# Rebuilding the destination inputs (`leadx`, `xs`) on GpSimd for layers 1 and 2, and new places for those two pieces in the vector engine's schedule

A Trainium2 kernel in raw Bass, reviewed for correctness before it was run.

## The reference

~~~python
import numpy as np
import jax
import jax.numpy as jnp
def _softmax(x, axis=-1):
    return jax.nn.softmax(x, axis=axis)
def _gelu(x):
    return jax.nn.gelu(x, approximate=True)
def _silu(x):
    return jax.nn.silu(x)
def _sigmoid(x):
    return jax.nn.sigmoid(x)
def _layernorm(x, axis=-1, eps=1e-05):
    m = jnp.mean(x, axis=axis, keepdims=True)
    v = jnp.var(x, axis=axis, keepdims=True)
    return (x - m) / jnp.sqrt(v + eps)
def _scatter_add(tgt, idx, src, axis=0):
    return tgt.at[idx].add(src)
def _segment_sum(src, seg, n):
    return jax.ops.segment_sum(src, seg, n)
kernel_name = 'mk_gnn_resnorm_d2_gnn_r32_285f93'
def setup_inputs(seed: int=0):
    np.random.seed(seed)
    _w = jnp.asarray
    def _rec_inputs():
        import jax
        import jax.numpy as jnp
        _gk = jax.random.key(seed)
        x = -0.0005121 + 1.001 * jax.random.normal(jax.random.fold_in(_gk, 1), (50000, 64), jnp.float32)
        src = jax.random.randint(jax.random.fold_in(_gk, 2), (50000,), 0, 50000, jnp.int32)
        dst = jax.random.randint(jax.random.fold_in(_gk, 3), (50000,), 0, 50000, jnp.int32)
        _o = jnp.argsort(dst, stable=True)
        src = src[_o]
        dst = dst[_o]
        edge_attr_64 = -9.77346e-05 + 0.999888 * jax.random.normal(jax.random.fold_in(_gk, 12), (50000, 64), jnp.float32)
        return (x, src, dst, edge_attr_64)
    x, src, dst, edge_attr_64 = _rec_inputs()
    def _L0_gnn_setup():
        import jax, jax.numpy as jnp
        import numpy as np
        N = 50000
        E = 25000
        D = 64
        L = 3
        LN_EPS = 1e-05
        def _transformer_conv(x, src, dst, edge_attr, Wq, bq, Wk, bk, Wv, bv, We, Ws, bs):
            q = x @ Wq + bq
            k = x @ Wk + bk
            v = x @ Wv + bv
            e = edge_attr @ We
            kj = k[src] + e
            alpha = jnp.sum(q[dst] * kj, axis=-1) / jnp.sqrt(jnp.float32(D))
            amax = jax.ops.segment_max(alpha, dst, num_segments=N)
            p = jnp.exp(alpha - amax[dst])
            denom = jax.ops.segment_sum(p, dst, num_segments=N)
            w = p / denom[dst]
            msg = (v[src] + e) * w[:, None]
            agg = jax.ops.segment_sum(msg, dst, num_segments=N)
            return agg + x @ Ws + bs
        def _layer_norm(x, gamma, beta):
            mu = jnp.mean(x, axis=-1, keepdims=True)
            var = jnp.mean(jnp.square(x - mu), axis=-1, keepdims=True)
            return (x - mu) * jax.lax.rsqrt(var + LN_EPS) * gamma + beta
        key = jax.random.key(seed)
        ks = jax.random.split(key, 16)
        s = 1.0 / np.sqrt(D)
        node_attr = jax.random.normal(ks[0], (N, D), dtype=jnp.float32)
        edge_attr = jax.random.normal(ks[1], (E, D), dtype=jnp.float32)
        edge_index = jax.random.randint(ks[2], (2, E), 0, N, dtype=jnp.int32)
        mk = lambda k: jax.random.normal(k, (L, D, D), dtype=jnp.float32) * s
        return {'node_attr': node_attr, 'edge_index': edge_index, 'edge_attr': edge_attr, 'Wq': mk(ks[3]), 'bq': jnp.zeros((L, D), jnp.float32), 'Wk': mk(ks[4]), 'bk': jnp.zeros((L, D), jnp.float32), 'Wv': mk(ks[5]), 'bv': jnp.zeros((L, D), jnp.float32), 'We': mk(ks[6]), 'Ws': mk(ks[7]), 'bs': jnp.zeros((L, D), jnp.float32), 'ln_gamma': jnp.ones((L - 1, D), jnp.float32), 'ln_beta': jnp.zeros((L - 1, D), jnp.float32)}
    _L0_gnn_all = _L0_gnn_setup()
    _L0_gnn_in = {k: v for k, v in _L0_gnn_all.items() if k in ('Wq', 'bq', 'Wk', 'bk', 'Wv', 'bv', 'We', 'Ws', 'bs', 'ln_gamma', 'ln_beta')}
    del _L0_gnn_all
    def _L1_gnn_setup():
        import jax, jax.numpy as jnp
        import numpy as np
        N_NODES = 50000
        N_EDGES = 25000
        DIM = 64
        N_HEADS = 4
        def _scatter_softmax(scores, dst, n_nodes):
            m = jax.ops.segment_max(scores, dst, num_segments=n_nodes)
            m = jnp.maximum(m, jnp.float32(-1000000000.0))
            ex = jnp.exp(scores - m[dst])
            denom = jax.ops.segment_sum(ex, dst, num_segments=n_nodes)
            return ex / (denom[dst] + 1e-09)
        key = jax.random.key(seed)
        ks = jax.random.split(key, 7)
        x = jax.random.normal(ks[0], (N_NODES, DIM), dtype=jnp.float32)
        Wq = jax.random.normal(ks[1], (DIM, DIM), dtype=jnp.float32) / np.sqrt(DIM)
        Wk = jax.random.normal(ks[2], (DIM, DIM), dtype=jnp.float32) / np.sqrt(DIM)
        Wv = jax.random.normal(ks[3], (DIM, DIM), dtype=jnp.float32) / np.sqrt(DIM)
        Wo = jax.random.normal(ks[4], (DIM, DIM), dtype=jnp.float32) / np.sqrt(DIM)
        src = jax.random.randint(ks[5], (N_EDGES,), 0, N_NODES, dtype=jnp.int32)
        dst = jax.random.randint(ks[6], (N_EDGES,), 0, N_NODES, dtype=jnp.int32)
        return {'x': x, 'Wq': Wq, 'Wk': Wk, 'Wv': Wv, 'Wo': Wo, 'src': src, 'dst': dst}
    _L1_gnn_all = _L1_gnn_setup()
    _L1_gnn_in = {k: v for k, v in _L1_gnn_all.items() if k in ('Wq', 'Wk', 'Wv', 'Wo')}
    del _L1_gnn_all
    return {'x': x, 'src': src, 'dst': dst, 'edge_attr_64': edge_attr_64, 'L0_gnn_Wq': _L0_gnn_in['Wq'], 'L0_gnn_bq': _L0_gnn_in['bq'], 'L0_gnn_Wk': _L0_gnn_in['Wk'], 'L0_gnn_bk': _L0_gnn_in['bk'], 'L0_gnn_Wv': _L0_gnn_in['Wv'], 'L0_gnn_bv': _L0_gnn_in['bv'], 'L0_gnn_We': _L0_gnn_in['We'], 'L0_gnn_Ws': _L0_gnn_in['Ws'], 'L0_gnn_bs': _L0_gnn_in['bs'], 'L0_gnn_ln_gamma': _L0_gnn_in['ln_gamma'], 'L0_gnn_ln_beta': _L0_gnn_in['ln_beta'], 'L1_gnn_Wq': _L1_gnn_in['Wq'], 'L1_gnn_Wk': _L1_gnn_in['Wk'], 'L1_gnn_Wv': _L1_gnn_in['Wv'], 'L1_gnn_Wo': _L1_gnn_in['Wo']}
def reference(x, src, dst, edge_attr_64, L0_gnn_Wq, L0_gnn_bq, L0_gnn_Wk, L0_gnn_bk, L0_gnn_Wv, L0_gnn_bv, L0_gnn_We, L0_gnn_Ws, L0_gnn_bs, L0_gnn_ln_gamma, L0_gnn_ln_beta, L1_gnn_Wq, L1_gnn_Wk, L1_gnn_Wv, L1_gnn_Wo):
    import jax
    import jax.numpy as jnp
    def _L0_gnn_ref(node_attr, edge_index, edge_attr, Wq, bq, Wk, bk, Wv, bv, We, Ws, bs, ln_gamma, ln_beta):
        import jax, jax.numpy as jnp
        import numpy as np
        N = 50000
        E = 25000
        D = 64
        L = 3
        LN_EPS = 1e-05
        def _transformer_conv(x, src, dst, edge_attr, Wq, bq, Wk, bk, Wv, bv, We, Ws, bs):
            q = x @ Wq + bq
            k = x @ Wk + bk
            v = x @ Wv + bv
            e = edge_attr @ We
            kj = k[src] + e
            alpha = jnp.sum(q[dst] * kj, axis=-1) / jnp.sqrt(jnp.float32(D))
            amax = jax.ops.segment_max(alpha, dst, num_segments=N)
            p = jnp.exp(alpha - amax[dst])
            denom = jax.ops.segment_sum(p, dst, num_segments=N)
            w = p / denom[dst]
            msg = (v[src] + e) * w[:, None]
            agg = jax.ops.segment_sum(msg, dst, num_segments=N)
            return agg + x @ Ws + bs
        def _layer_norm(x, gamma, beta):
            mu = jnp.mean(x, axis=-1, keepdims=True)
            var = jnp.mean(jnp.square(x - mu), axis=-1, keepdims=True)
            return (x - mu) * jax.lax.rsqrt(var + LN_EPS) * gamma + beta
        src, dst = (edge_index[0], edge_index[1])
        x = node_attr
        for i in range(L):
            x = _transformer_conv(x, src, dst, edge_attr, Wq[i], bq[i], Wk[i], bk[i], Wv[i], bv[i], We[i], Ws[i], bs[i])
            x = jax.nn.relu(x)
            if i < L - 1:
                x = _layer_norm(x, ln_gamma[i], ln_beta[i])
        return jax.nn.log_softmax(x, axis=1)
    def _L1_gnn_ref(x, Wq, Wk, Wv, Wo, src, dst):
        import jax, jax.numpy as jnp
        import numpy as np
        N_NODES = 50000
        N_EDGES = 25000
        DIM = 64
        N_HEADS = 4
        def _scatter_softmax(scores, dst, n_nodes):
            m = jax.ops.segment_max(scores, dst, num_segments=n_nodes)
            m = jnp.maximum(m, jnp.float32(-1000000000.0))
            ex = jnp.exp(scores - m[dst])
            denom = jax.ops.segment_sum(ex, dst, num_segments=n_nodes)
            return ex / (denom[dst] + 1e-09)
        N, D = x.shape
        H = N_HEADS
        Dh = D // H
        q = (x @ Wq).reshape(N, H, Dh)
        k = (x @ Wk).reshape(N, H, Dh)
        v = (x @ Wv).reshape(N, H, Dh)
        scores = jnp.einsum('ehd,ehd->eh', q[dst], k[src]) / jnp.sqrt(jnp.float32(Dh))
        alpha = _scatter_softmax(scores, dst, N)
        agg = jax.ops.segment_sum(alpha[:, :, None] * v[src], dst, num_segments=N)
        return agg.reshape(N, D) @ Wo
    edge_index = jnp.stack([src, dst])
    x = _layernorm(x + _L0_gnn_ref(x, edge_index, edge_attr_64, L0_gnn_Wq, L0_gnn_bq, L0_gnn_Wk, L0_gnn_bk, L0_gnn_Wv, L0_gnn_bv, L0_gnn_We, L0_gnn_Ws, L0_gnn_bs, L0_gnn_ln_gamma, L0_gnn_ln_beta), axis=-1)
    x = _layernorm(x + _L1_gnn_ref(x, L1_gnn_Wq, L1_gnn_Wk, L1_gnn_Wv, L1_gnn_Wo, src, dst), axis=-1)
    return x
_drawn_inputs = setup_inputs
def setup_inputs(seed=0):
    import zlib
    import numpy as np
    out = dict(_drawn_inputs(seed))
    spreads = {'L0_gnn_bq': (0.0, 0.1),
     'L0_gnn_bk': (0.0, 0.1),
     'L0_gnn_bv': (0.0, 0.1),
     'L0_gnn_bs': (0.0, 0.1),
     'L0_gnn_ln_gamma': (1.0, 0.2),
     'L0_gnn_ln_beta': (0.0, 0.1)}
    factors = {}
    for name, (base, spread) in spreads.items():
        noise = np.random.default_rng([zlib.crc32(name.encode()), seed]).standard_normal(out[name].shape)
        drawn = base * np.exp(spread * noise) if base else spread * noise
        out[name] = jnp.asarray(drawn.astype(out[name].dtype))
    for name, factor in factors.items():
        out[name] = (out[name] * factor).astype(out[name].dtype)
    return out
~~~

## The kernel before

This version passed the check below.

Parts that the change does not touch are left out, as marked.

~~~python
from contextlib import ExitStack
import concourse.bass as bass
from concourse import mybir
F32 = mybir.dt.float32
BF16 = mybir.dt.bfloat16
I32 = mybir.dt.int32
ALU = mybir.AluOpType
ACT = mybir.ActivationFunctionType
AX = mybir.AxisListType
P = 128
D = 64
C = 4
MAPC = 14
NODEC = 8
GROUP = 4
SPLIT = 112
NEVER = -1.0e30
SKIP = 1 << 20
HEADW = 16
LAYERS = (0, 1, 2, 3)
class Half:
    def __init__(self, i, par):
        self.i, self.par = i, par
        self.k = 2 * i + par
    def plus(self, off):
        n = self.par + off
        return Half(self.i + n // 2, n % 2)
    def exists(self, halves):
        return not isinstance(self.k, int) or 0 <= self.k < halves
    def cols(self):
        return bass.ds(self.k * C, C)
class Signal:
    def __init__(self, sem, halves, step=1, layers=LAYERS):
        self.sem, self.halves, self.step, self.layers = sem, halves, step, layers
    def at(self, layer, k, n=None):
        before = self.halves * sum(x < layer for x in self.layers)
        return k * self.step + (before * self.step + (self.step if n is None else n))
# ... lines 38 to 50 left out
def run(eng, halves, step, lo, hi):
# ... lines 52 to 57 left out
    for s in range(2 * stop, hi + 1):
        step(Half(s // 2, s % 2))
def stage(fn, h, off, halves):
    h = h.plus(off)
    if h.exists(halves):
        fn(h)
def gnn_kernel(nc, x, src, dst, edge_attr, Wq, bq, Wk, bk, Wv, bv, We, Ws, bs, gamma, beta, Wq1, Wk1, Wv1, Wo1, out):
    N, E = x.shape[0], src.shape[0]
    COLS = -(-E // (P * 2 * C)) * 2 * C
    HALVES = COLS // C
    EP = P * COLS
    LASTC = E - (P - 1) * COLS
    FULL = LASTC // C
    MAPH = COLS // MAPC
    BLOCK = P * NODEC
    BLOCKS = -(-N // BLOCK)
    TAILP = (N - (BLOCKS - 1) * BLOCK) // NODEC
    RUN = -(-N // P)
    while N % RUN:
        RUN += 1
    NH = D // HEADW
    R = D + NH
    assert LASTC % C == 0 and LASTC > 0 and COLS % MAPC == 0 and MAPH % 2 == 0 and HALVES % 2 == 0
    assert (BLOCKS - 1) * BLOCK + TAILP * NODEC == N and E % 16 == 0
    rows = [x] + [nc.dram_tensor(f"rows{l}", (N + EP, D), F32, kind="Internal").ap() for l in (1, 2, 3)]
    acc_d = nc.dram_tensor("acc_rows", (EP, D), F32, kind="Internal").ap()
    skip_d = nc.dram_tensor("skip_rows", (EP, D), F32, kind="Internal").ap()
    x0_d = nc.dram_tensor("x_at_dst", (EP, D), F32, kind="Internal").ap()
    etail_d = nc.dram_tensor("edge_tail", ((P - SPLIT) * COLS, D), F32, kind="Internal").ap()
    dpad = nc.dram_tensor("dst_padded", (EP + 2,), I32, kind="Internal").ap()
    where_d = nc.dram_tensor("row_of_node", (N, 1), I32, kind="Internal").ap()
    def by_edge(t):
        return t.rearrange("(p j) d -> p j d", p=P)
    with ExitStack() as ctx:
        def sb(name, shape, dt=F32):
            return ctx.enter_context(nc.sbuf_tensor(name, shape, dt))
        def sem(name):
            return ctx.enter_context(nc.semaphore(name))
# ... lines 96 to 111 left out
        M = sb("M", [P, NH, COLS + 1])
        S = sb("S", [P, NH, COLS + 1])
# ... lines 114 to 132 left out
        T = sb("T", [P, 2, C, 2, D])
# ... lines 134 to 169 left out
        psT = [ctx.enter_context(nc.psum_tensor(f"psT{i}", [P, 512], F32)) for i in (0, 1)]
        psX = [ctx.enter_context(nc.psum_tensor(f"psX{i}", [P, 512], F32)) for i in (0, 1)]
        psKV = [ctx.enter_context(nc.psum_tensor(f"psKV{i}", [P, 512], F32)) for i in (0, 1)]
        psQ = [ctx.enter_context(nc.psum_tensor(f"psQ{i}", [P, 512], F32)) for i in (0, 1)]
        with ExitStack() as tmp:
            def ts(name, shape, dt=F32):
                return tmp.enter_context(nc.sbuf_tensor(name, shape, dt))
# ... lines 177 to 210 left out
            with nc.Block() as block:
                @block.sync
                def _(sp):
# ... lines 214 to 226 left out
                    for off, tile in ((1, cur), (2, nxt), (0, prv)):
                        sp.dma_start(tile[:, :], dpad[off:off + EP].rearrange("(p j) -> p j", p=P)).then_inc(shifted, 16)
                    sp.wait_ge(split_ready, 1)
                    for part in range(3):
# ... lines 231 to 236 left out
                def _(pool):
                    nc.gpsimd.memset(ident[:, :], 0.0).then_inc(consts, 1)
                    pool.wait_ge(consts, 1)
                    nc.gpsimd.affine_select(out=ident[:, :], in_=ident[:, :], compare_op=ALU.not_equal, fill=1.0, base=0,
                                            pattern=[[-1, P]], channel_multiplier=1).then_inc(consts, 1)
                    nc.gpsimd.iota(pos_i[:, :], pattern=[[1, COLS]], base=N, channel_multiplier=COLS).then_inc(consts, 1)
                    nc.gpsimd.iota(nodes[:, :], pattern=[[1, RUN]], base=0, channel_multiplier=RUN).then_inc(consts, 1)
                    pool.wait_ge(consts, 4)
                    pool.dma_start(where_d.rearrange("(p j) o -> p (j o)", j=RUN), nodes[0:N // RUN, :]).then_inc(table_in, 16)
# ... lines 246 to 259 left out
                def _(dve):
# ... lines 261 to 315 left out
                    link(tsc(flagrows[:, 1, :], ends[:, 3:4].broadcast_to([P, R]), -NEVER, NEVER, ALU.mult, ALU.add))
                    nc.vector.tensor_copy(flagrows[:, 2, :], ends[:, 1:2].broadcast_to([P, R])).then_inc(flags_made, 1)
                    dve.wait_ge(flags_T, 1)
                    for j, k in enumerate(("wpen", "cpen", "noend")):
                        link(nc.vector.tensor_copy(ctile[k][:, :], psT[0][0:R, j * P:(j + 1) * P]))
        with ExitStack() as tmp:
            def ts(name, shape, dt=F32):
                return tmp.enter_context(nc.sbuf_tensor(name, shape, dt))
# ... lines 324 to 341 left out
            GROUPS = BLOCKS // GROUP
# ... lines 343 to 379 left out
            with nc.Block() as block:
                @block.sync
                def _(sp):
                    W1 = MAPH // 2
                    for phase in (0, 1):
                        def ring(i, par):
                            cols = bass.ds((2 * i + par) * MAPC, MAPC)
                            wait(sp, map_done[par], (i + phase * W1) * (16 * MAPC))
                            if phase == 0:
                                sp.dma_start(mapidx[:, par, :], end_i[:, cols]).then_inc(map_in[par], 16)
                                sp.dma_start(mapval[:, par, :], pos_i[:, cols]).then_inc(map_in[par], 16)
                                return
                            if not (isinstance(i, int) and i == 0):
                                sp.dma_start(row_i[:, bass.ds((2 * i + par - 2) * MAPC, MAPC)],
                                             mapval[:, par, :]).then_inc(map_kept[par], 16)
                                wait(sp, map_kept[par], i * 16)
                            sp.dma_start(mapidx[:, par, :], src_i[:, cols]).then_inc(map_in[par], 16)
                        for par in (0, 1):
                            ring(0, par)
# ... lines 399 to 458 left out
                def _(act):
# ... lines 460 to 462 left out
                    def store(i, t):
                        for b in blocks(i):
                            n_val.wait(act, i, t, b)
                            act.dma_start(block_rows(out if t == 3 else rows[t + 1], i, b),
                                          nval[0:parts(i), b, t, :, :]).then_inc(nst[t][b], 16)
                    def relu(i, t, b):
                        n_mm.wait(act, i, t, b)
                        nc.scalar.activation(na[:, b], psB[b][:, :].rearrange("p (c d) -> p c d", d=D), ACT.Relu).then_inc(n_relu.sem, 1)
# ... lines 471 to 509 left out
                def _(dve):
                    LINKS = 11
                    tt, tsc = nc.vector.tensor_tensor, nc.vector.tensor_scalar
                    def body(i):
# ... lines 514 to 519 left out
                        def need(step):
                            dve.wait_ge(n_link, first + step)
                        def wide(small):
                            return small.unsqueeze(2).broadcast_to([P, NODEC, D])
                        for t in range(4):
                            h = [na[:, b] if t < 3 else nval[:, b, 2] for b in blocks(i)]
                            if t == 2:
# ... lines 527 to 530 left out
                                for b in blocks(i):
                                    need(maxima[b])
                                    tt(h[b], h[b], wide(nsmall[:, b, 0, :]), ALU.subtract).then_inc(n_z.sem, 1)
                                for b in blocks(i):
                                    n_ez.wait(dve, i, 0, b)
# ... lines 536 to 558 left out
                            for b in blocks(i):
                                need(means[b])
                                tt(ncen[:, b], h[b], wide(nsmall[:, b, 1, :]), ALU.subtract).then_inc(n_cen.sem, 1)
                            for b in blocks(i):
                                n_sq.wait(dve, i, t, b)
                                nc.vector.reduce_sum(nvar[:, b, :], nsq[:, b], AX.X).then_inc(n_var.sem, 1)
                            for b in blocks(i):
                                n_rstd.wait(dve, i, t, b)
                                wait(dve, nst[t][b], i * 16)
                                tt(nval[:, b, t], ncen[:, b], wide(nrstd[:, b, :]), ALU.mult).then_inc(n_val.sem, 1)
                        assert n[0] == len(blocks(i)) * LINKS
                    over_groups(dve, body)
# ... lines 571 to 608 left out
        for l in LAYERS:
            H = NH if l == 3 else 1
            F = D // H
            RL = D + H
            SCALE = float(F) ** -0.5
            lag = 3 if l > 1 else 2
            G = 2 * D if l < 3 else D
# ... lines 616 to 619 left out
            def split(t):
                return t.rearrange("p c (h f) -> p c h f", h=H)
            def wide(small):
                return small.unsqueeze(2).broadcast_to([P, C, D])
            def link_from(eng, semaphore, start):
# ... lines 625 to 630 left out
            with nc.Block() as block:
                @block.sync
                def _(sp):
                    def load(h):
                        after(sp, transposed, l, h.plus(-2))
                        for lo, hi, t in ((0, SPLIT, edge_attr[0:SPLIT * COLS, :]), (SPLIT, P, etail_d)):
                            e = t.rearrange("(p j) d -> p j d", j=COLS)
                            sp.dma_start(T[lo:hi, h.par, :, 1, :], e[:, h.cols(), :]).then_inc(edges_in.sem[h.par], 16)
                    def load_x0(h):
                        after(sp, res_done, l, h.plus(-2))
                        sp.dma_start(x0[:, h.par, :, :], by_edge(x0_d)[:, h.cols(), :]).then_inc(x0_in.sem[h.par], 16)
                    def keep(h):
                        landed(sp, gathered_x, l, h)
                        sp.dma_start(by_edge(x0_d)[:, h.cols(), :], xs[:, h.par, :, :]).then_inc(x0_out.sem[h.par], 16)
                    def store_skip(h):
                        after(sp, qs_ready, l, h)
                        sp.dma_start(by_edge(skip_d)[:, h.cols(), :], qs[:, h.par, :, D:2 * D]).then_inc(skip_out.sem[h.par], 16)
                    def store(h):
                        after(sp, acc_step, l, h)
                        sp.dma_start(by_edge(acc_d)[:, h.cols(), :], acc[:, h.par * C:(h.par + 1) * C, :]).then_inc(acc_out.sem[h.par], 16)
                    def store_value(h):
                        after(sp, value_ready, l, h)
                        sp.dma_start(by_edge(rows[l + 1][N:N + EP, :])[:, h.cols(), :], feats[:, h.cols(), :]).then_inc(rows_out.sem[h.par], 16)
                    def step(h):
                        if l < 3:
                            stage(store_skip, h, -1, HALVES)
                            stage(load, h, 2, HALVES)
                        if l == 2:
                            stage(load_x0, h, 0, HALVES)
                        if l == 0:
                            stage(keep, h, 1, HALVES)
                        stage(store, h, -1, HALVES)
                        if l < 3:
                            stage(store_value, h, -lag, HALVES)
                    run(sp, HALVES, step, -2, HALVES + lag - 1)
                    for landing_ in (acc_out, skip_out, rows_out, x0_out):
                        if l in landing_.layers:
                            for p in (0, 1):
                                landed(sp, landing_, l, Half(HALVES // 2 - 1, p))
                @block.gpsimd
                def _(pool):
                    bound = pool.to_reg(N - 1 if l == 0 else N + EP - 1)
                    last_node = pool.to_reg(N - 1)
                    last_pos = pool.to_reg(EP - 1)
                    last_row = pool.to_reg(N + EP - 1)
                    def gather_rows(tile, table, index, bnd, semaphore):
                        nc.gpsimd.indirect_dma_start(tile, None, table, bass.IndirectOffsetOnAxis(index, 0),
                                                     bounds_check=bnd, oob_is_err=False).then_inc(semaphore, 16)
                    def scatter_rows(table, index, tile, bnd, semaphore):
                        nc.gpsimd.indirect_dma_start(table, bass.IndirectOffsetOnAxis(index, 0), tile, None,
                                                     bounds_check=bnd, oob_is_err=False).then_inc(semaphore, 16)
                    def gather(h):
                        after(pool, transposed, l, h.plus(-2))
                        after(pool, idx_ready, l, h)
                        if l == 0:
                            landed(pool, x0_out, l, h.plus(-2))
                        pool.sem_inc(pool_step, 1)
                        for c in range(C):
                            gather_rows(T[:, h.par, c, 0, :] if l < 3 else T3[:, h.par, c, :], rows[l], idxr[:, h.par, 0, c:c + 1], bound, gathered.sem[h.par])
                            if l == 0:
                                gather_rows(xs[:, h.par, c, :], rows[0], idxr[:, h.par, 1, c:c + 1], bound, gathered_x.sem[h.par])
                    def scatter(h):
                        after(pool, oidx_ready, l, h)
                        after(pool, value_ready, l, h)
                        pool.sem_inc(pool_step, 1)
                        for c in range(C):
                            scatter_rows(out, oidx[:, h.par, c:c + 1], yout[:, h.par, c, :], last_node, out_done.sem[h.par])
                    def step(h):
                        stage(gather, h, 2, HALVES)
                        if l == 3:
                            stage(scatter, h, -lag, HALVES)
                    run(pool, HALVES, step, -2, HALVES + lag - 1)
                    for p in (0, 1):
                        for landing_ in (acc_out, skip_out, out_done, rows_out):
                            if l in landing_.layers:
                                landed(pool, landing_, l, Half(HALVES // 2 - 1, p))
                    pool.wait_ge(fix_preset.sem, at(fix_preset, l))
                    pool.sem_inc(pool_step, 1)
                    gather_rows(rf[:, 0:D], acc_d, lead_i[:, 0:1], last_pos, fix_in)
                    if l < 3:
                        gather_rows(rx[:, 0, :], skip_d, lead_i[:, 0:1], last_pos, fix_in)
                        gather_rows(rx[:, 1, :], x0_d, lead_i[:, 0:1], last_pos, fix_in)
                    pool.wait_ge(fix_ready.sem, at(fix_ready, l))
                    pool.sem_inc(pool_step, 1)
                    if l < 3:
                        scatter_rows(rows[l + 1], lead_i[:, 1:2], fix[:, :], last_row, fix_out.sem)
                    else:
                        scatter_rows(out, lead_i[:, 2:3], fix[:, :], last_node, fix_out.sem)
                    pool.wait_ge(fix_out.sem, at(fix_out, l))
                @block.tensor
                def _(pe):
                    def transposes(h):
                        p = h.par
                        landed(pe, gathered, l, h)
                        if l < 3:
                            landed(pe, edges_in, l, h)
                        if l == 0:
                            landed(pe, gathered_x, l, h)
                        else:
                            after(pe, xs_ready, l, h)
                        after(pe, fT_ready, l, h.plus(-2))
                        if l < 3:
                            after(pe, xT_ready, l, h.plus(-2))
                            for c in range(C):
                                nc.tensor.transpose(psT[p][:, c * P:(c + 1) * P], T[:, p, c, :, :].rearrange("p t d -> p (t d)"), ident[:, :])
                        else:
                            for g in range(2):
                                nc.tensor.transpose(psT[p][:, g * P:(g + 1) * P],
                                                    T3[:, p, 2 * g:2 * g + 2, :].rearrange("p c d -> p (c d)"), ident[:, :])
                        for g in range(2):
                            o = psX[p][:, g * P:(g + 1) * P] if l < 3 else psT[p][:, (2 + g) * P:(3 + g) * P]
                            ins = nc.tensor.transpose(o, xs[:, p, 2 * g:2 * g + 2, :].rearrange("p c d -> p (c d)"), ident[:, :])
                        ins.then_inc(transposed.sem, 1)
                    def products(h):
                        p = h.par
# ... lines 746 to 800 left out
                    else:
                        pe.wait_ge(fix_ready.sem, at(fix_ready, l))
                        nc.tensor.transpose(psX[0][0:D, 0:P], fix[:, :], ident[:, :]).then_inc(fix_T.sem, 1)
                        pe.wait_ge(init_ready.sem, at(init_ready, l))
                        nc.tensor.transpose(psX[1][:, 0:D], cR[0:D, 1:P + 1], ident[0:D, 0:D]).then_inc(init_T.sem, 1)
                @block.scalar
                def _(act):
# ... lines 808 to 815 left out
                    def indices(h):
                        p = h.par
                        landed(act, gathered, l, h.plus(-2))
                        if l == 0:
                            landed(act, gathered_x, l, h.plus(-2))
                            nc.scalar.copy(idxr[:, p, 1, :], dst_i[:, h.cols()])
                        nc.scalar.copy(idxr[:, p, 0, :], (src_i if l == 0 else row_i)[:, h.cols()]).then_inc(idx_ready.sem, 1)
                    def queries(h):
                        p = h.par
# ... lines 825 to 829 left out
                    def residual(h):
                        after(act, xs_ready, l, h)
                        after(act, added, l, h.plus(-2))
                        nc.scalar.copy(x0[:, h.par, :, :], xs[:, h.par, :, :]).then_inc(res_ready.sem, 1)
                    def variance(h):
                        p = h.par
# ... lines 836 to 895 left out
                def _(dve):
                    tt, tsc = nc.vector.tensor_tensor, nc.vector.tensor_scalar
                    def kv_of(h):
                        return psKV[h.par][:, :].rearrange("p (c d) -> p c d", c=C)
                    def lead_part(h):
                        after(dve, xs_ready, l, h.plus(-1))
                        tt(leadx[:, :, :], wide(lead[:, h.cols()]), fix[:, :].unsqueeze(1).broadcast_to([P, C, D]), ALU.mult).then_inc(lead_x.sem, 1)
                    def inputs(h):
                        after(dve, transposed, l, h.plus(-2))
                        if l == 3:
                            after(dve, res_ready, l, h.plus(-2))
                        after(dve, lead_x, l, h)
                        tt(xs[:, h.par, :, :], leadx[:, :, :], feats[:, h.cols(), :], ALU.add).then_inc(xs_ready.sem, 1)
                    def qk_product(h):
                        after(dve, kv_ready, l, h)
                        after(dve, qs_ready, l, h)
                        tt(prod[:, :, :], kv_of(h)[:, :, 0:D], qs[:, h.par, :, 0:D], ALU.mult).then_inc(prod_done.sem, 1)
                    def scores(h):
                        after(dve, prod_done, l, h)
                        nc.vector.reduce_sum(heads(alpha[:, h.par, :]).rearrange("p h c -> p c h"), split(prod[:, :, :]), AX.X).then_inc(alpha_done.sem, 1)
                    def maxima(h):
                        j, am = h.k * C, heads(alpha[:, h.par, :])
                        after(dve, alpha_done, l, h)
                        if l == 3:
                            am = heads(alphac[:, :])
                            tsc(am, heads(alpha[:, h.par, :]), -1.0e9 / SCALE, None, ALU.max).then_inc(floor_done.sem, 1)
                            after(dve, floor_done, l, h)
                        for hd in range(H):
                            ins = nc.vector.tensor_tensor_scan(M[:, hd, bass.ds(j + 1, C)], pen[:, h.cols()], am[:, hd, :],
                                                               M[:, hd, bass.ds(j, 1)], ALU.add, ALU.max)
                        ins.then_inc(max_done.sem, 1)
                    def decays(h):
                        after(dve, max_done, l, h)
                        after(dve, dif_ready, l, h.plus(-1))
                        tt(heads(dif0[:, :]), M[:, 0:H, bass.ds(h.k * C, C)], pen[:, h.cols()].unsqueeze(1).broadcast_to([P, H, C]),
                           ALU.add).then_inc(dif0_done.sem, 1)
                    def exponents(h):
                        p, m = h.par, M[:, 0:H, bass.ds(h.k * C + 1, C)]
                        after(dve, exp_ready, l, h.plus(-2))
# ... lines 935 to 949 left out
                    def accumulate(c):
                        def piece(h):
                            p, decay = h.par, heads(ex[:, h.par, 0, :])
                            before = acc[:, (p * C + c - 1) % (2 * C), :]
# ... lines 954 to 960 left out
                            else:
                                tt(carry[:, :].rearrange("p (h f) -> p h f", h=H), before.rearrange("p (h f) -> p h f", h=H),
                                   decay[:, :, c:c + 1].broadcast_to([P, H, F]), ALU.mult).then_inc(carried.sem, 1)
                                wait(dve, carried.sem, carried.at(l, h.k, c + 1))
                                ins = tt(acc[:, p * C + c, :], carry[:, :], pv[:, c, :], ALU.add)
                            ins.then_inc(acc_step.sem, 1)
                        return piece
                    acc0, acc1, acc2, acc3 = (accumulate(c) for c in range(C))
                    def divisors(h):
                        after(dve, sum_done, l, h)
                        after(dve, sinv_done, l, h.plus(-1))
                        tsc(heads(stot[:, :]), S[:, 0:H, bass.ds(h.k * C + 1, C)], 1.0e-9 if l == 3 else 0.0, None, ALU.add).then_inc(seps_done.sem, 1)
                    def inverses(h):
                        after(dve, norm_done, l, h.plus(-1))
                        after(dve, seps_done, l, h)
                        nc.vector.reciprocal(heads(sinv[:, :]), heads(stot[:, :])).then_inc(sinv_done.sem, 1)
                    def aggregates(h):
                        p = h.par
                        after(dve, sinv_done, l, h)
# ... lines 980 to 984 left out
                        tt(split(t1[:, :, :]), split(acc[:, p * C:(p + 1) * C, :]), over_features(heads(sinv[:, :])), ALU.mult).then_inc(norm_done.sem, 1)
                    def skip_added(h):
                        if l < 3:
                            after(dve, norm_done, l, h)
# ... lines 989 to 993 left out
                    relu_out = yout[:, 0] if l == 2 else t3[:, :, :]
                    def relu(h):
                        if l == 2:
                            after(dve, z_ready, l, h.plus(-1))
                        after(dve, added, l, h)
                        tsc(relu_out, t2[:, :, :], 0.0, None, ALU.max).then_inc(relu_done.sem, 1)
                    def row_maxima(h):
                        after(dve, relu_done, l, h)
                        nc.vector.reduce_max(hmax[:, :], relu_out, AX.X).then_inc(hmax_done.sem, 1)
                    def less_maximum(h):
                        after(dve, hmax_done, l, h)
                        tt(t1[:, :, :], relu_out, wide(hmax[:, :]), ALU.subtract).then_inc(z_ready.sem, 1)
                    def exp_sum(h):
                        after(dve, ez_ready, l, h)
                        nc.vector.reduce_sum(esum[:, :], ez[:, :, :], AX.X).then_inc(esum_ready.sem, 1)
                    def less_log(h):
                        after(dve, ln_ready, l, h)
                        after(dve, res_done, l, h.plus(-1))
                        tt(yout[:, 1], t1[:, :, :], wide(lns[:, :]), ALU.subtract).then_inc(lsm_done.sem, 1)
                    def x0_added(h):
                        after(dve, cen_ready, l, h.plus(-1))
                        after(dve, lsm_done, l, h)
                        landed(dve, x0_in, l, h)
                        tt(t3[:, :, :], yout[:, 1], x0[:, h.par, :, :], ALU.add).then_inc(res_done.sem, 1)
                    def row_sums(h):
                        after(dve, (relu_done, relu_done, res_done, added)[l], l, h)
                        nc.vector.reduce_sum(csum[:, :], t3[:, :, :], AX.X).then_inc(fsum_done.sem, 1)
                    def means(h):
                        after(dve, fsum_done, l, h)
                        tsc(mean[:, :], csum[:, :], 1.0 / D, None, ALU.mult).then_inc(mean_done.sem, 1)
                    def centred(h):
                        after(dve, mean_done, l, h)
                        after(dve, value_ready, l, h.plus(-2))
                        tt(cen[:, h.par, :, :], t3[:, :, :], wide(mean[:, :]), ALU.subtract).then_inc(cen_ready.sem, 1)
                    def row_scales(h):
                        after(dve, rstd_ready, l, h)
                        after(dve, value_ready, l, h.plus(-1))
                        tt(rmask[:, :], rstd[:, h.par, :], ownlast[:, h.cols()], ALU.mult).then_inc(rmask_done.sem, 1)
                    def values(h):
                        p = h.par
                        after(dve, rmask_done, l, h)
                        if l == 3:
                            landed(dve, out_done, l, h.plus(-2))
                            nc.vector.tensor_copy(oidx[:, p, :], out_i[:, h.cols()]).then_inc(oidx_ready.sem, 1)
                        target = feats[:, h.cols(), :] if l < 3 else yout[:, p, :, :]
                        tt(target, cen[:, p, :, :], wide(rmask[:, :]), ALU.mult).then_inc(value_ready.sem, 1)
                    pieces = [(weighted, -1), (qk_product, 0), (totals, -1), (acc0, -1), (scores, 0), (acc1, -1)]
                    if l == 2:
                        pieces += [(exp_sum, -2)]
                    pieces += [(maxima, 0), (acc2, -1), (decays, 0), (acc3, -1), (exponents, 0), (divisors, -1), (row_scales, -lag),
                               (inverses, -1)] + ([(less_log, -2)] if l == 2 else []) + [(values, -lag)]
                    x_at_dst = [(lead_part, 2), (inputs, 2)] if l > 0 else [(None, 0), (None, 0)]
                    if l < 2:
                        pieces += [(aggregates, -1), x_at_dst[0], (skip_added, -1), x_at_dst[1], (relu, -1), (row_sums, -1),
                                   (means, -1), (centred, -1)]
                    elif l == 2:
                        pieces += [(aggregates, -1), (x0_added, -2), (skip_added, -1), (row_sums, -2), (relu, -1),
                                   (means, -2), (row_maxima, -1), (centred, -2), x_at_dst[0], (less_maximum, -1), x_at_dst[1]]
                    else:
                        pieces += [(skip_added, -2), (aggregates, -1), (row_sums, -2), x_at_dst[0], (means, -2), x_at_dst[1],
                                   (centred, -2)]
                    pieces = [(piece, off) for piece, off in pieces if piece]
                    def step(h):
                        for piece, off in pieces:
                            stage(piece, h, off, HALVES)
                    run(dve, HALVES, step, -2, HALVES + lag - 1)
                    link, n = link_from(dve, c_link, chain.get("dve", 0))
                    after(dve, value_ready, l, Half(HALVES // 2 - 1, 1))
                    after(dve, max_done, l, Half(HALVES // 2 - 1, 1))
                    lm = leadend[:, :].unsqueeze(1).broadcast_to([P, H, COLS])
                    link(tt(big[:, 0:H, :], M[:, 0:H, 1:COLS + 1], lm, ALU.mult))
                    link(nc.vector.reduce_sum(fsm[:, 0:H], big[:, 0:H, :], AX.X))
                    hb = [P, H, F]
                    def spread(tile, small):
                        link(nc.vector.tensor_copy(tile[:, 0:D].rearrange("p (h f) -> p h f", h=H), small.unsqueeze(2).broadcast_to(hb)))
                        link(nc.vector.tensor_copy(tile[:, D:RL], small))
                    spread(rmF, fsm[:, 0:H])
                    link(nc.vector.tensor_copy(fsm[:, 4:4 + H], M[:, 0:H, COLS:COLS + 1].rearrange("p h o -> p (h o)")))
                    spread(rm, fsm[:, 4:4 + H])
                    link(tt(big[:, 0:H, :], S[:, 0:H, 1:COLS + 1], lm, ALU.mult))
                    link(nc.vector.memset(rf[:, :], 0.0))
                    link(nc.vector.memset(rx[:, :, :], 0.0))
                    nc.vector.reduce_sum(rf[:, D:RL], big[:, 0:H, :], AX.X).then_inc(fix_preset.sem, 1)
                    dve.wait_ge(fix_preset.sem, at(fix_preset, l))
                    link(nc.vector.tensor_copy(ra[:, 0:D], acc[:, 2 * C - 1, :]))
                    link(nc.vector.tensor_copy(ra[:, D:RL], S[:, 0:H, COLS:COLS + 1].rearrange("p h o -> p (h o)")))
                    dve.wait_ge(fix_in, 48 * (l + 1) if l < 3 else 48 * 3 + 16)
                    nc.vector.tensor_copy(fsm[:, 0:1], ends[:, 0:1]).then_inc(ends_ready.sem, 1)
                    dve.wait_ge(ends_T.sem, at(ends_T, l))
                    c = {k: v[0:RL, :] for k, v in ctile.items()}
                    for j, k in enumerate(("m", "a", "mF", "f")):
                        link(nc.vector.tensor_copy(c[k], psT[0][0:RL, j * P:(j + 1) * P]))
                    link(nc.vector.memset(cG[:, 0:1], NEVER))
                    link(nc.vector.memset(cA[:, 0:1], 0.0))
                    g0, g1 = cG[0:RL, 0:P], cG[0:RL, 1:P + 1]
                    link(nc.vector.tensor_tensor_scan(g1, c["wpen"], c["m"], NEVER, ALU.add, ALU.max))
                    link(tt(c["t"], g0, c["wpen"], ALU.add))
                    link(tt(c["d1"], c["t"], g1, ALU.subtract))
                    tt(c["d2"], c["m"], g1, ALU.subtract).then_inc(w_ready.sem, 1)
                    dve.wait_ge(w_exp.sem, at(w_exp, l))
                    link(tt(c["t"], c["e2"], c["a"], ALU.mult))
                    link(nc.vector.tensor_tensor_scan(cA[0:RL, 1:P + 1], c["e1"], c["t"], 0.0, ALU.mult, ALU.add))
                    link(tt(c["a"], g0, c["cpen"], ALU.add))
                    link(tt(c["t"], c["a"], c["mF"], ALU.max))
                    link(tt(c["d1"], c["a"], c["t"], ALU.subtract))
                    tt(c["d2"], c["mF"], c["t"], ALU.subtract).then_inc(m_ready.sem, 1)
                    dve.wait_ge(m_exp.sem, at(m_exp, l))
# ... lines 1101 to 1103 left out
                    dve.wait_ge(tot_T.sem, at(tot_T, l))
                    link(tsc(fsm[:, 0:H], psT[1][:, D:RL], ends[:, 1:2], 1.0e-9 if l == 3 else None, ALU.add,
                             *([ALU.add] if l == 3 else [])))
                    link(nc.vector.reciprocal(fsm[:, 4:4 + H], fsm[:, 0:H]))
                    link(tt(fb[:, :].rearrange("p (h f) -> p h f", h=H), psT[1][:, 0:D].rearrange("p (h f) -> p h f", h=H),
                            fsm[:, 4:4 + H].unsqueeze(2).broadcast_to(hb), ALU.mult))
                    if l < 3:
                        link(tt(fc[:, :], fb[:, :], rx[:, 0, :], ALU.add))
# ... lines 1112 to 1118 left out
                    if l == 2:
                        link(nc.vector.reduce_max(fsm[:, 0:1], fb[:, :], AX.X))
                        tsc(fa[:, :], fb[:, :], fsm[:, 0:1], None, ALU.subtract).then_inc(f_z.sem, 1)
                        dve.wait_ge(f_ez.sem, at(f_ez, l))
                        nc.vector.reduce_sum(fsm[:, 0:1], fc[:, :], AX.X).then_inc(f_es.sem, 1)
# ... lines 1124 to 1127 left out
                    link(tsc(fsm[:, 3:4], fsm[:, 2:3], 1.0 / D, None, ALU.mult))
                    tsc(fcen[:, :], fb[:, :], fsm[:, 3:4], None, ALU.subtract).then_inc(f_cen.sem, 1)
                    dve.wait_ge(f_rstd.sem, at(f_rstd, l))
                    tsc(fix[:, :], fcen[:, :], fsm[:, 6:7], ends[:, 0:1], ALU.mult, ALU.mult).then_inc(fix_ready.sem, 1)
                    if l < 3:
                        dve.wait_ge(fix_T.sem, at(fix_T, l))
# ... lines 1134 to 1146 left out
_INS = ["x", "src", "dst", "edge_attr_64", "L0_gnn_Wq", "L0_gnn_bq", "L0_gnn_Wk", "L0_gnn_bk", "L0_gnn_Wv", "L0_gnn_bv",
        "L0_gnn_We", "L0_gnn_Ws", "L0_gnn_bs", "L0_gnn_ln_gamma", "L0_gnn_ln_beta", "L1_gnn_Wq", "L1_gnn_Wk", "L1_gnn_Wv",
        "L1_gnn_Wo"]
def kernel(**inputs):
# ... lines 1151 to 1155 left out
    for name in _INS:
        a = np.ascontiguousarray(inputs[name])
        arrays[f"in_{name}"] = a
        args.append(nc.dram_tensor(f"in_{name}", a.shape, mybir.dt.from_np(a.dtype), kind="ExternalInput").ap())
    out = nc.dram_tensor("out_0", inputs["x"].shape, F32, kind="ExternalOutput").ap()
# ... lines 1161 to 1163 left out
~~~

## The change

The vector engine is the busiest engine in the edge loop, so the two elementwise pieces that form `xs = lead * fix + feats` move to GpSimd in layers 1 and 2, where that engine otherwise only issues gathers. The semaphores `lead_x` and `xs_ready` keep their counts, so the tensor and scalar engines need no change. In layer 3 GpSimd also issues the output scatters, so the pieces stay on the vector engine. There they go earlier in the step, between `exponents` and `row_scales`, so that `xs` is ready sooner for the tensor engine.

~~~diff
--- before.py
+++ after.py
@@ -694,10 +694,19 @@
                         after(pool, value_ready, l, h)
                         pool.sem_inc(pool_step, 1)
                         for c in range(C):
                             scatter_rows(out, oidx[:, h.par, c:c + 1], yout[:, h.par, c, :], last_node, out_done.sem[h.par])
+                    def inputs(h):
+                        after(pool, xs_ready, l, h.plus(-1))
+                        nc.gpsimd.tensor_tensor(leadx[:, :, :], wide(lead[:, h.cols()]), fix[:, :].unsqueeze(1).broadcast_to([P, C, D]),
+                                                ALU.mult).then_inc(lead_x.sem, 1)
+                        after(pool, transposed, l, h.plus(-2))
+                        after(pool, lead_x, l, h)
+                        nc.gpsimd.tensor_tensor(xs[:, h.par, :, :], leadx[:, :, :], feats[:, h.cols(), :], ALU.add).then_inc(xs_ready.sem, 1)
                     def step(h):
                         stage(gather, h, 2, HALVES)
+                        if l in (1, 2):
+                            stage(inputs, h, 2, HALVES)
                         if l == 3:
                             stage(scatter, h, -lag, HALVES)
                     run(pool, HALVES, step, -2, HALVES + lag - 1)
                     for p in (0, 1):
@@ -1039,21 +1048,19 @@
                         tt(target, cen[:, p, :, :], wide(rmask[:, :]), ALU.mult).then_inc(value_ready.sem, 1)
                     pieces = [(weighted, -1), (qk_product, 0), (totals, -1), (acc0, -1), (scores, 0), (acc1, -1)]
                     if l == 2:
                         pieces += [(exp_sum, -2)]
-                    pieces += [(maxima, 0), (acc2, -1), (decays, 0), (acc3, -1), (exponents, 0), (divisors, -1), (row_scales, -lag),
-                               (inverses, -1)] + ([(less_log, -2)] if l == 2 else []) + [(values, -lag)]
-                    x_at_dst = [(lead_part, 2), (inputs, 2)] if l > 0 else [(None, 0), (None, 0)]
+                    pieces += [(maxima, 0), (acc2, -1), (decays, 0), (acc3, -1), (exponents, 0)] + [(lead_part, 2)] * (l == 3)
+                    pieces += [(divisors, -1)] + [(inputs, 2)] * (l == 3) + [(row_scales, -lag), (inverses, -1)]
+                    pieces += [(less_log, -2)] * (l == 2) + [(values, -lag)]
                     if l < 2:
-                        pieces += [(aggregates, -1), x_at_dst[0], (skip_added, -1), x_at_dst[1], (relu, -1), (row_sums, -1),
+                        pieces += [(aggregates, -1), (skip_added, -1), (relu, -1), (row_sums, -1),
                                    (means, -1), (centred, -1)]
                     elif l == 2:
                         pieces += [(aggregates, -1), (x0_added, -2), (skip_added, -1), (row_sums, -2), (relu, -1),
-                                   (means, -2), (row_maxima, -1), (centred, -2), x_at_dst[0], (less_maximum, -1), x_at_dst[1]]
+                                   (means, -2), (row_maxima, -1), (centred, -2), (less_maximum, -1)]
                     else:
-                        pieces += [(skip_added, -2), (aggregates, -1), (row_sums, -2), x_at_dst[0], (means, -2), x_at_dst[1],
-                                   (centred, -2)]
-                    pieces = [(piece, off) for piece, off in pieces if piece]
+                        pieces += [(skip_added, -2), (aggregates, -1), (row_sums, -2), (means, -2), (centred, -2)]
                     def step(h):
                         for piece, off in pieces:
                             stage(piece, h, off, HALVES)
                     run(dve, HALVES, step, -2, HALVES + lag - 1)
~~~

## The check

The check is the build for the chip, then a run in the instruction-level simulator with its race detector on. The run must end, and the outputs must be finite and agree with the reference within bounds. The ways it can end:

A. it passes
B. a data race: two accesses to the same memory (SBUF, PSUM or DRAM) that nothing orders, a PSUM bank conflict among them
C. a semaphore race: a wait that different increments can meet, or an increment or clear that is not ordered with a wait and can change what the wait sees
D. deadlock or hang: instructions wait on each other for ever, whether the build finds the cycle, the simulator stops, or the run times out
E. NaN or inf turns up in an output or on the way
F. wrong values: finite, but they differ from the reference by more than the check allows
G. a read of memory that was never written or still holds another tile's data, or an access out of bounds
H. the build refuses the kernel: no space, an operand or instruction that the hardware rules do not allow, or a check of the builder such as low-precision accumulation
I. the chip stops the program with an error

## The review, before the run

Sizes: COLS = 49·8 = 392 and HALVES = 98. Parts of the file are not shown, so the bodies of `after` and of layer 3's `skip_added` are inferred from their uses.

**Layers 1 and 2, GpSimd.**
- `leadx`: `lead_x` orders its write before its read. The next write waits on `xs_ready` of h-1, whose instruction is the reader. Both operations use the same partitions and have a semaphore between them, so the Q7 cores' lack of mutual ordering does no harm.
- `xs`: two slots. The rewrite waits on `transposed` of h-2. In these layers the only visible reader is the tensor engine; `keep` runs only at `l == 0`, and `residual` serves layer 3.
- `feats`: GpSimd reads columns k, and the vector engine's `values` rewrites them at step k + lag. The path `xs_ready` → `transposed` → products → `kv_ready` → … → `rmask_done` orders the read first.
- `fix`: it is rewritten after `value_ready` of half 97, which follows the last `xs_ready` by the same path. The previous layer's write lies in an earlier block.
- Counts: one `lead_x` and one `xs_ready` per half, 98 per layer, as before. The incrementing engine changes only between blocks, so no wait can be met by two sources.
- GpSimd order: `gather` of h+2 already waits for `transposed` of h, so `inputs` adds no new backward dependence. Steps -2 and -1 supply halves 0 and 1. No cycle found.
- Operands are all SBUF tiles and none is PSUM, so GpSimd may access them. The fp32 arithmetic is the same. Register-held offsets in GpSimd compute operands are new here, a small build risk.

**Layer 3, vector engine.** This place deserves the least trust. The old order was `(skip_added, -2), (aggregates, -1), (row_sums, -2), x_at_dst[0], (means, -2), x_at_dst[1]`. The new one puts `inputs` after `divisors` and before `row_scales`, `inverses`, `values` and `skip_added`. Each wait in the moved pieces must therefore be met without later work of the same step.

- `lead_part` of h+2 waits on `xs_ready` of h+1, from the previous step. Safe.
- `inputs` of h+2 waits on `transposed` of h. `qk_product` of h already needed `kv_ready` of h, so this is met.
- `inputs` also has `if l == 3: after(dve, res_ready, l, h.plus(-2))`. In step h this means `res_ready` of half h.
- `res_ready` comes from the scalar engine's `residual(h)`, which first does `after(act, added, l, h.plus(-2))` because `x0` has two slots. It needs `added` of half h-2.
- In layer 3 `added` should come from `skip_added`. `row_sums` waits on `added` there and reads `t3`, and `skip_added` is listed before it at the same offset. It runs at offset -2, so `skip_added` of half h-2 is in step h, now behind `inputs`.

Traced by step in layer 3:
- Steps -2 and -1: `inputs` of halves 0 and 1 has no earlier half to wait for.
- Step 0: `inputs(2)` needs `residual(0)`, whose `added` wait names half -2 and is already met.
- Step 1: `inputs(3)` needs `residual(1)`, also free.
- Step 2: `inputs(4)` needs `res_ready` of half 2. `residual(2)` needs `added` of half 0. `skip_added(0)` is in step 2 of the vector engine, after `inputs(4)`.

The vector engine waits for the scalar engine, which waits for an instruction queued behind the blocked one. VectorE's queue is strict FIFO (the Trainium skill, "TensorE: Matmul & The Clock Gate"), so `skip_added(0)` cannot overtake. `res_ready` stays at two increments for the layer and `added` at none. In the old order `skip_added` of h-2 came before `inputs` of h+2, so the same waits were satisfied.

Layers 1 and 2 escape because the GpSimd `inputs` has no `res_ready` wait. They should run to the end, so layer 3 is where the run stops, and no earlier race turned up.

Chances: A 5%, B 3%, C 1%, D 87%, E 0.5%, F 1%, G 0.5%, H 1.5%, I 0.5%.

Forecast: D.

## The result

The version deadlocked.

~~~text
DeadlockException: Deadlock detected!
simulate(): machine quiescent with 6 timeline(s) still parked — deadlock:
  core 0 I-10448: parked on SemWait { wait: SyncWait { sync_type: semaphore, id: 207, ant_name: Some("res_ready"), wait_mode: sem_ge_imm, wait_value: Some(3), wait_reg: None }, receive_overhead_ns: 11 }
  core 0 I-9247: parked on SemWait { wait: SyncWait { sync_type: semaphore, id: 193, ant_name: Some("acc_step"), wait_mode: sem_ge_imm, wait_value: Some(1188), wait_reg: None }, receive_overhead_ns: 0 }
  core 0 I-9353: parked on SemWait { wait: SyncWait { sync_type: semaphore, id: 216, ant_name: Some("oidx_ready"), wait_mode: sem_ge_imm, wait_value: Some(1), wait_reg: None }, receive_overhead_ns: 8 }
  core 0 I-9595: parked on SemWait { wait: SyncWait { sync_type: semaphore, id: 194, ant_name: Some("norm_done"), wait_mode: sem_ge_imm, wait_value: Some(296), wait_reg: None }, receive_overhead_ns: 12 }
  core 0 I-9921: parked on SemWait { wait: SyncWait { sync_type: semaphore, id: 195, ant_name: Some("added"), wait_mode: sem_ge_imm, wait_value: Some(295), wait_reg: None }, receive_overhead_ns: 8 }
  core 0 I-9923: parked on DeviceAcquire { device: Engine { engine: Activation, component: WAIT_STAGE }, role: OTHER, parts: DeviceParts { mask: 65535, mode: 0 } }
  Core 0: DVE waits for ACT, ACT waits for DVE.
  The program has branches, so an instruction said to be still to come may never run.
  Core 0: DVE is stuck at I-10448 (EventSemaphore, just before kernel.py:917): res_ready (Sem207) is 2 and must be >= 3. ACT I-9921 (TensorCopy, kernel.py:842) would add 1, but ACT is stuck at it; 9 more instructions would add to it.
  Core 0: ACT is stuck at I-9921 (TensorCopy, kernel.py:842): added (Sem195) is 294 and must be >= 295. DVE I-10455 (TensorTensor, kernel.py:1002) would add 1, but comes 5 instructions after I-10448, where DVE is stuck; 11 more instructions would add to it.
  Core 0: PL is stuck at I-9353 (EventSemaphore, just before kernel.py:680): oidx_ready (Sem216) is 0 and must be >= 1. DVE I-10528 (TensorCopy, kernel.py:1046) would add 1, but comes 49 instructions after I-10448, where DVE is stuck; 11 more instructions would add to it.
  Core 0: SP is stuck at I-9247 (DMACopy, kernel.py:650): acc_step (Sem193) is 1184 and must be >= 1188. DVE I-10483 (TensorTensor, kernel.py:974) would add 1, but comes 22 instructions after I-10448, where DVE is stuck; 39 more instructions would add to it.
[cut]
~~~

## The repair

A later version passed the same check. Against the failing version:

~~~diff
--- before.py
+++ after.py
@@ -1043,29 +1043,29 @@
                         after(dve, rmask_done, l, h)
                         if l == 3:
                             landed(dve, out_done, l, h.plus(-2))
                             nc.vector.tensor_copy(oidx[:, p, :], out_i[:, h.cols()]).then_inc(oidx_ready.sem, 1)
                         target = feats[:, h.cols(), :] if l < 3 else yout[:, p, :, :]
                         tt(target, cen[:, p, :, :], wide(rmask[:, :]), ALU.mult).then_inc(value_ready.sem, 1)
                     pieces = [(weighted, -1), (qk_product, 0), (totals, -1), (acc0, -1), (scores, 0), (acc1, -1)]
                     if l == 2:
                         pieces += [(exp_sum, -2)]
-                    pieces += [(maxima, 0), (acc2, -1), (decays, 0), (acc3, -1), (exponents, 0)] + [(lead_part, 2)] * (l == 3)
-                    pieces += [(divisors, -1)] + [(inputs, 2)] * (l == 3) + [(row_scales, -lag), (inverses, -1)]
+                    pieces += [(maxima, 0), (acc2, -1), (decays, 0), (acc3, -1), (exponents, 0), (divisors, -1)]
+                    pieces += [(row_scales, -lag), (inverses, -1)]
                     pieces += [(less_log, -2)] * (l == 2) + [(values, -lag)]
                     if l < 2:
                         pieces += [(aggregates, -1), (skip_added, -1), (relu, -1), (row_sums, -1),
                                    (means, -1), (centred, -1)]
                     elif l == 2:
                         pieces += [(aggregates, -1), (x0_added, -2), (skip_added, -1), (row_sums, -2), (relu, -1),
                                    (means, -2), (row_maxima, -1), (centred, -2), (less_maximum, -1)]
                     else:
-                        pieces += [(skip_added, -2), (aggregates, -1), (row_sums, -2), (means, -2), (centred, -2)]
+                        pieces += [(skip_added, -2), (aggregates, -1), (row_sums, -2), (lead_part, 2), (means, -2), (inputs, 2), (centred, -2)]
                     def step(h):
                         for piece, off in pieces:
                             stage(piece, h, off, HALVES)
                     run(dve, HALVES, step, -2, HALVES + lag - 1)
                     link, n = link_from(dve, c_link, chain.get("dve", 0))
                     after(dve, value_ready, l, Half(HALVES // 2 - 1, 1))
                     after(dve, max_done, l, Half(HALVES // 2 - 1, 1))
                     lm = leadend[:, :].unsqueeze(1).broadcast_to([P, H, COLS])
                     link(tt(big[:, 0:H, :], M[:, 0:H, 1:COLS + 1], lm, ALU.mult))
~~~

## Which parts matter

Each of these was run through the same check:

- only the part of the repair at lines 1052 to 1053 (from `pieces += [(maxima, 0), (acc2, -1), (decays, 0), (acc3, -1), (exponent`) of the failing version: deadlocked, as before
- only the part of the repair at lines 1062 to 1062 (from `pieces += [(skip_added, -2), (aggregates, -1), (row_sums, -2), (means,`) of the failing version: failed with a data race ("RaceCondition: Single-core race (core 0) / WRITE(leadx) without proper synchronization with prior op READ(leadx) which is DVE instruction #8581, but this WRITE is only synchronized with DVE instructions through #8580. / Prior Instruction I-10305 : DVE TensorTensor wait:S[lead_x]>=197 out=[dt.float32@xs_set:[[512, 128], [1, 256]]] in=[dt.float32@leadx_set:[[256, 128], [1, 256]], dt.float32@feats_set:[[25088, 128], [1, 256]]] op=AluOpType.add  update:S[xs_ready]++1")

## Why

The fault is the new place of `inputs` in layer 3, in the line `pieces += [(divisors, -1)] + [(inputs, 2)] * (l == 3) + [(row_scales, -lag), (inverses, -1)]`. The piece now stands ahead of `(skip_added, -2)`, which the layer's last `pieces` line appends.

Two waits close the cycle, and the change touches neither. On the vector engine, `inputs` has `if l == 3: after(dve, res_ready, l, h.plus(-2))`. On the scalar engine, `residual` has `after(act, added, l, h.plus(-2))` before the copy that increments `res_ready`. So `inputs` of half k needs `residual` of half k-2, which needs `added` of half k-4. `inputs` runs at offset 2 and `skip_added` at offset -2, so the two pieces that meet in one step are four halves apart.

In step 2 the code order on the vector engine is `inputs` for half 4, then `skip_added` for half 0. On the scalar engine, `residual` for half 2 has its `added` wait before its increment. The vector engine therefore stops at `inputs`. The scalar engine stops at `residual`, and the increment it needs is queued behind the stopped vector instruction.

The message gives the same numbers. `res_ready` is 2 and must reach 3: halves 0 and 1 are done and half 2 is wanted, which fits a semaphore counted in layer 3 alone. `added` is 294 = 3·98, three whole layers, and must reach 295, half 0 of layer 3.

The lines agree too. The change inserts nine lines further up, so `kernel.py:917` is the addition in `inputs` and `kernel.py:842` is the copy in `residual`. `kernel.py:1002` is the last line of `skip_added`, left out above, and the tool says that it raises `added` and "comes 5 instructions after I-10448, where DVE is stuck".

The other reported waits follow from this one. `acc_step` is 1184 = 3·392 + 8, so accumulation is finished for halves 0 and 1, which is right for step 2 at offset -1. The stores and scatters wait for later vector work.

The repair takes both pieces out of the early place and restores the old layer-3 list: `(skip_added, -2), (aggregates, -1), (row_sums, -2), (lead_part, 2), (means, -2), (inputs, 2), (centred, -2)`. `added` of half h-2 is now raised before `inputs` of half h+2 waits, so the cycle is gone. This cures the fault and does not merely silence the check. The GpSimd `inputs` for layers 1 and 2 stays as it was in the version that passes, so it has nothing to do with the deadlock.

The two parts of the repair are one move, and each alone makes another broken program:
- Lines 1052 to 1053 alone remove the pieces from layer 3 altogether. No engine then raises `xs_ready` in that layer, and `transposes` waits for it at `after(pe, xs_ready, l, h)`. That version deadlocked. Its message is not shown, so this reading of it rests on the code.
- Line 1062 alone keeps the early copies and adds later ones, so each half runs the pieces twice. The race names a read of `leadx` with wait `lead_x` >= 197 = 2·98 + 1, half 0 of layer 3. The write is best read as the second `lead_part`, whose only wait is on `xs_ready` of the half before. This race comes from the duplication, and the run says nothing against the late order.

Not settled: whether moving only `inputs` back would be enough. `lead_part` waits only on `xs_ready` of the previous half, so its early place looks harmless by the code, but that version was not run.

## On a chip

The same program would hang on a chip: the vector and scalar engines each wait on a semaphore whose only remaining increments lie behind the other's wait, and the Trainium skill's page "Debugging Trainium Hangs" gives unsatisfiable semaphore waits as a cause of kernel hangs. This rests on that page, the code and the simulator's counts; no run on a chip is shown.

## The review in hindsight

The review was right, in letter and in mechanism. The deciding step was to take the moved piece's waits one at a time and ask which step, and which place within the step, raises each. `lead_part` and the `transposed` wait were closed; `res_ready` was followed through `residual(h)` to `added`, and from there to `skip_added` at offset -2, "now behind `inputs`".

It then counted from step -2 until the first `added` wait that names a real half: "Step 2: `inputs(4)` needs `res_ready` of half 2. `residual(2)` needs `added` of half 0." The tool's 2 against 3 and 294 against 295 are those two waits, and they match the review's line "`res_ready` stays at two increments for the layer and `added` at none".

The body of layer 3's `skip_added` was not shown. The review marked as inferred that it raises `added`, and the tool confirmed it. Its finding that the GpSimd part was sound is supported too, since the passing version keeps that part.

## What to carry to other kernels

When a piece of a software-pipelined step moves earlier on an in-order engine, list each of its waits, find the increment that meets it, and go on through the waits that stand before that increment on its own engine. If the chain returns to the same engine, the instruction that raises the semaphore must come earlier in program order, and two pieces of one step can depend on each other across several halves. Work through the first steps with real half numbers, because the first few waits may name halves that do not exist and so hide the cycle. When a repair moves code, removal and insertion belong together: here each alone failed, and the half that ran the pieces twice failed with a race that the complete move does not have.
